# A change to a kernel

A Trainium2 kernel in raw Bass. Each change is traced through the code before it is run; then its result is given, and at the end why.

## The inputs

From the reference program:

~~~python
kernel_name = 'mk_gnn_resnorm_d1_gnn_r32_4e9b6c'
_drawn_inputs = setup_inputs
def setup_inputs(seed: int=0):
    np.random.seed(seed)
    _w = jnp.asarray
    def _rec_inputs():
        import jax
        import jax.numpy as jnp
        _gk = jax.random.key(seed)
        x = -0.000202 + 1 * jax.random.normal(jax.random.fold_in(_gk, 1), (3125, 128), jnp.float32)
        _s = jax.random.randint(jax.random.fold_in(_gk, 2), (25000,), 0, 3125, jnp.int32)
        _d = jax.random.randint(jax.random.fold_in(_gk, 3), (25000,), 0, 3125, jnp.int32)
        _loop = jnp.arange(3125, dtype=jnp.int32)
        src = jnp.concatenate([_s, _d, _loop])
        dst = jnp.concatenate([_d, _s, _loop])
        _o = jnp.argsort(dst, stable=True)
        src = src[_o]
        dst = dst[_o]
        edge_attr_128 = -8.513e-05 + 0.999844 * jax.random.normal(jax.random.fold_in(_gk, 12), (53125, 128), jnp.float32)
        return (x, src, dst, edge_attr_128)
    x, src, dst, edge_attr_128 = _rec_inputs()
    def _L0_gnn_setup():
        import jax, jax.numpy as jnp
        import numpy as np
        N_NODES = 50000
        N_EDGES = 20000
        EMB = 128
        BN_EPS = 1e-05
        key = jax.random.key(seed)
        ks = jax.random.split(key, 8)
        node_feat = jax.random.normal(ks[0], (N_NODES, EMB), dtype=jnp.float32)
        edge_feat = jax.random.normal(ks[1], (N_EDGES, EMB), dtype=jnp.float32)
        src = jax.random.randint(ks[2], (N_EDGES,), 0, N_NODES, dtype=jnp.int64)
        dst = jax.random.randint(ks[3], (N_EDGES,), 0, N_NODES, dtype=jnp.int64)
        eps = jnp.zeros((1,), dtype=jnp.float32)
        W1 = jax.random.normal(ks[4], (EMB, 2 * EMB), dtype=jnp.float32) * (1.0 / np.sqrt(EMB))
        b1 = jnp.zeros((2 * EMB,), dtype=jnp.float32)
        gamma = jnp.ones((2 * EMB,), dtype=jnp.float32)
        beta = jnp.zeros((2 * EMB,), dtype=jnp.float32)
        W2 = jax.random.normal(ks[5], (2 * EMB, EMB), dtype=jnp.float32) * (1.0 / np.sqrt(2 * EMB))
        b2 = jnp.zeros((EMB,), dtype=jnp.float32)
        return {'node_feat': node_feat, 'edge_feat': edge_feat, 'src': src, 'dst': dst, 'eps': eps, 'W1': W1, 'b1': b1, 'gamma': gamma, 'beta': beta, 'W2': W2, 'b2': b2}
    _L0_gnn_all = _L0_gnn_setup()
    _L0_gnn_in = {k: v for k, v in _L0_gnn_all.items() if k in ('eps', 'W1', 'b1', 'gamma', 'beta', 'W2', 'b2')}
    del _L0_gnn_all
    return {'x': x, 'src': src, 'dst': dst, 'edge_attr_128': edge_attr_128, 'L0_gnn_eps': _L0_gnn_in['eps'], 'L0_gnn_W1': _L0_gnn_in['W1'], 'L0_gnn_b1': _L0_gnn_in['b1'], 'L0_gnn_gamma': _L0_gnn_in['gamma'], 'L0_gnn_beta': _L0_gnn_in['beta'], 'L0_gnn_W2': _L0_gnn_in['W2'], 'L0_gnn_b2': _L0_gnn_in['b2']}
def setup_inputs(seed=0):
    import zlib
    import numpy as np
    out = dict(_drawn_inputs(seed))
    spreads = {'L0_gnn_b1': (0.0, 0.1),
     'L0_gnn_gamma': (1.0, 0.2),
     'L0_gnn_beta': (0.0, 0.1),
     'L0_gnn_b2': (0.0, 0.1)}
    factors = {}
    for name, (base, spread) in spreads.items():
        noise = np.random.default_rng([zlib.crc32(name.encode()), seed]).standard_normal(out[name].shape)
        drawn = base * np.exp(spread * noise) if base else spread * noise
        out[name] = jnp.asarray(drawn.astype(out[name].dtype))
    for name, factor in factors.items():
        out[name] = (out[name] * factor).astype(out[name].dtype)
    return out
~~~

## The kernel

This version passes the check below. Parts that the changes do not touch are left out, as marked.

~~~python
from contextlib import ExitStack
import concourse.bass as bass
from concourse import mybir
ALU = mybir.AluOpType
ACT = mybir.ActivationFunctionType
AX_X = mybir.AxisListType.X
F32 = mybir.dt.float32
F16 = mybir.dt.float16
BF16 = mybir.dt.bfloat16
I32 = mybir.dt.int32
U32 = mybir.dt.uint32
P = 128
BANK = 512
LN_EPS = 1e-5
BN_EPS = 1e-5
ROWS = 2
GROUP = P * ROWS
WIN = 20
CHUNK = 3
STEPS_A = 12
ORDER = "CGCGCCGCGCCGCCGG"
LAG = 2
A_C = ORDER.count("C")
A_G = ORDER.count("G")
FILLS = ((4, 7), (7, 10), (10, 12))
B_C = 4
HALF = 4
RING = 4
RING_C = 3
SPARE = 72
PAD = 8192
PARTS = 3
def gnn_layer(nc, x, src, dst, edge, eps, w1, b1, gamma, beta, w2, b2, out):
    N, D = x.shape
    E = src.shape[0]
    H = w1.shape[1]
    HH = H // P
    NT = -(-N // P)
    NL = N - (NT - 1) * P
    NB = -(-N // BANK)
    Q = -(-E // (2 * GROUP))
    QW = 2 * GROUP
    QL = E - (Q - 1) * QW
    G = 2 * Q
    GL = E - (G - 1) * GROUP
    T = G * ROWS
    GC = STEPS_A * A_C
    GF = A_G
    CHUNKS = A_C // CHUNK
    STEP_W = A_C + A_G
    WA = GF
    WB = WA + STEPS_A * STEP_W
    GB = GC + GF + STEPS_A * A_G
    TILES = [-(-NT // (hi - lo)) for lo, hi in FILLS]
    NT_C = max(n * (hi - lo) for n, (lo, hi) in zip(TILES, FILLS))
    STARTS = [0] + [2 * ((lo * A_C * GROUP * N // E - SPARE // 2) // 2) for lo, hi in FILLS]
    CNT = 2 * -(-(-(-(GC - 1) * GROUP * N // E) + SPARE // 2 + WIN) // 2)
    SIZES = [hi - lo for lo, hi in zip(STARTS, STARTS[1:] + [CNT])]
    EARLY = list(range(STARTS[-1] // BANK))
    PLAIN = list(range(-(-CNT // BANK), NB - 1))
    BLOCKS = EARLY + PLAIN + list(range(len(EARLY), PLAIN[0])) + [NB - 1]
    LAST = 3
    KEYS = NT * WIN
    HJ = 2 * ROWS
    assert D == P and H == HH * P and GL > 0 and Q <= P and 4 * Q <= BANK and QW - QL <= GL
    assert A_G < G - GB < 2 * HALF + 2 and KEYS <= BANK and max(SIZES) <= BANK and NT == 4 * (NB - 1) + 1
    assert A_C == CHUNKS * CHUNK and A_C % RING_C == 0 and STEP_W % RING == 0 and HALF < A_G and RING_C < RING
    assert max(TILES) <= STEP_W and FILLS[-1][1] == STEPS_A and NT <= B_C * (G - GB - LAST) + 1
    place_c = [p for p in range(STEP_W) if ORDER[p] == "C"]
    place_g = [p for p in range(STEP_W) if ORDER[p] == "G"]
    def halves(n):
        return (0, HALF), (HALF, n)
    def width(b):
        return min(BANK, N - b * BANK)
    def rows_of(t):
        return NL if t == NT - 1 else P
    x_main = x[0:(NT - 1) * P, :].rearrange("(t p) d -> p t d", p=P)
    out_v = out[0:(NT - 1) * P, :].rearrange("(t p) d -> p t d", p=P)
    with ExitStack() as ctx:
        def sb(name, shape, dt=F32):
            return ctx.enter_context(nc.sbuf_tensor(name, shape, dt))
        def sem(name):
            return ctx.enter_context(nc.semaphore(name))
        big = sb("big", [P, NT_C * CNT // 2])
        at = [0]
        def part(n):
            v = big[:, at[0]:at[0] + n]
            at[0] += n
            assert at[0] <= NT_C * CNT // 2
            return v
        cnt = big[:, :].bitcast(F16).rearrange("p (t n) -> p t n", t=NT_C)
        cnt32 = big[:, :].rearrange("p (t n) -> p t n", t=NT_C)
        hT = part(HH * N).rearrange("p (h n) -> p h n", h=HH)
        oN = part(NT * D).rearrange("p (t d) -> p t d", d=D)
        hit_all = part(NB * BANK).rearrange("p (b n) -> p b n", b=NB)
# ... lines 96 to 100 left out
        T_SET = -(-at[0] // (CNT // 2))
        at[0] = 0
        xN = sb("xN", [P, NT, D])
        xp = sb("xp", [P, NT_C, PARTS, D], BF16)
        aggT = sb("aggT", [P, N + WIN])
        w1_sb = sb("w1_sb", [P, H])
# ... lines 107 to 109 left out
        ones = sb("ones", [P, P])
        zeros = sb("zeros", [P, P])
        diff = sb("diff", [P, P])
        ident = sb("ident", [P, P])
# ... lines 114 to 127 left out
        TESTS = 8 + len(FILLS)
# ... lines 129 to 143 left out
        hit_f = sb("hit_f", [P, A_G, ROWS, WIN])
# ... lines 145 to 162 left out
        ps = ctx.enter_context(nc.psum_tensor("ps", [P, 8, BANK], F32))
        SUMS = RING
# ... lines 165 to 197 left out
        s_hg = sem("s_hg")
# ... lines 199 to 203 left out
        s_ca = sem("s_ca")
        s_agg = sem("s_agg")
        s_blk = sem("s_blk")
        s_ba = sem("s_ba")
# ... lines 208 to 241 left out
        def load_firsts(eng, name, i):
            regs = [eng.alloc_register(f"{name}{n}") for n in range(STEP_W)]
            eng.load(regs, firsts_a[0:1, bass.ds(i * STEP_W, STEP_W)])
            return [nc.snap(r, donate=True, min_val=0, max_val=CNT - WIN if ORDER[(n - LAG) % STEP_W] == "C" else N - 1)
                    for n, r in enumerate(regs)]
        def upper(v):
            return v.bitcast(BF16).rearrange("p (c two) -> p c two", two=2)[:, :, 1]
# ... lines 249 to 256 left out
        def _(sp):
# ... lines 258 to 263 left out
            def chunk(c, a):
                sp.dma_start(ebuf[:, a, :, :], edge_g[:, bass.ds(c * CHUNK, CHUNK), :]).then_inc(s_edge[a], 16)
            def slot(g, k):
                sp.dma_start(egat[:, k, :], edge_g[:, bass.ds(g, 1), :].rearrange("p a c -> p (a c)")
                             ).then_inc(s_eg[k], 16)
# ... lines 269 to 275 left out
                def group(g):
                    sp.dma_start(ebuf[:, 0, 0, :], edge_g[:, g, :]).then_inc(s_ge, 16)
# ... lines 278 to 289 left out
            with sp.Else():
# ... lines 291 to 294 left out
                with sp.Fori(1, STEPS_A) as i:
                    for w in range(STEP_W):
                        if ORDER[w] == "G":
                            k = place_g.index(w)
                            sp.wait_ge(s_win, i * STEP_W + (WA - STEP_W + w + 1))
                            slot(i * A_G + (g0 + k), k)
                        elif place_c.index(w) % CHUNK == CHUNK - 1:
                            a = place_c.index(w) // CHUNK
                            sp.wait_ge(s_win, i * STEP_W + (WA - STEP_W + w + 1))
                            chunk(i * CHUNKS + a, a)
                sp.wait_ge(s_win, WB - STEP_W + place_c[CHUNK - 1] + 1)
                chunk(STEPS_A * CHUNKS, 0)
                for n in range(G - 1 - GB):
                    k = n % A_G
                    sp.wait_ge(s_win, WB - STEP_W + place_g[k] + 1 if n == k else WB + k + 1)
                    slot(GB + n, k)
                k = (G - 1 - GB) % A_G
                sp.wait_ge(s_win, WB + k + 1)
                sp.dma_start(egat[tail_r:tail_r + 1, k, 0:D], tail_1).then_inc(s_tail, 16)
                sp.dma_start(egat[0:tail_r, k, :], tail_v).then_inc(s_tail, 16)
# ... lines 315 to 325 left out
        def _(pool):
            nc.gpsimd.memset(xN[:, NT - 1, :], 0.0).then_inc(s_xz, 1)
            nc.gpsimd.iota(diff[:, :], [[1, P]], base=0, channel_multiplier=-1,
                           allow_small_or_imprecise_dtypes=True).then_inc(s_cst, 1)
            nc.gpsimd.memset(ones[:, :], 1.0).then_inc(s_cst, 1)
            nc.gpsimd.iota(iota_w[:, :, :], [[0, HALF * ROWS], [1, WIN]], base=0, channel_multiplier=0,
                           allow_small_or_imprecise_dtypes=True).then_inc(s_cst, 1)
            nc.gpsimd.iota(iota_k[:, :], [[1, KEYS]], base=0, channel_multiplier=0,
                           allow_small_or_imprecise_dtypes=True).then_inc(s_cst, 1)
            nc.gpsimd.iota(iota_b[:, :], [[1, BANK]], base=0, channel_multiplier=0,
                           allow_small_or_imprecise_dtypes=True).then_inc(s_cst, 1)
            pool.wait_ge(s_flag, 1)
            flag = pool.value_load(wide[0:1, 0:1], min_val=0, max_val=1)
            src_c = srci[:, :, :].rearrange("p q k -> p (q k)")
            def gather(to, ix, op=ALU.bypass):
                pool.sem_inc(s_go, 1)
                return nc.gpsimd.indirect_dma_start(to, None, x[:, :], bass.IndirectOffsetOnAxis(ap=ix, axis=0),
                                                    compute_op=op)
            with pool.If(flag != 0):
                with pool.Fori(0, G) as g:
                    pool.wait_ge(s_gm, g * 2)
                    nc.gpsimd.tensor_copy(idx[:, 0, 0:ROWS], src_c[:, bass.ds(g * ROWS, ROWS)]).then_inc(s_gx, 1)
                    pool.wait_ge(s_gx, g + 1)
                    for j in range(ROWS):
                        gather(grow[:, j, :], idx[:, 0, j:j + 1]).then_inc(s_gg, 16)
                    pool.wait_ge(s_gg, g * 32 + 32)
            with pool.Else():
                def stage(g, a, n, count):
                    nc.gpsimd.tensor_copy(idx[:, a, 0:n * ROWS], src_c[:, bass.ds(g * ROWS, n * ROWS)]).then_inc(s_ix, 1)
                    pool.wait_ge(s_ix, count)
                def rows(a, k, loaded):
                    pool.wait_ge(s_eg[k], loaded)
                    for j in range(ROWS):
                        n = (k - a * HALF) * ROWS + j
                        gather(egat[:, k, j * D:(j + 1) * D], idx[:, a, n:n + 1], ALU.add).then_inc(s_gat[k], 16)
                def landed(k, done):
                    pool.wait_ge(s_gat[k], done * 16 * ROWS)
                for a, (k0, k1) in enumerate(halves(GF)):
                    stage(GC + k0, a, k1 - k0, a + 1)
# ... lines 365 to 388 left out
        def _(act):
# ... lines 390 to 396 left out
            for k, v in enumerate((b1, gamma, beta)):
                act.dma_start(col[:, k, :], v.rearrange("(h p) -> p h", p=P),
                              allow_slow_non_contiguous=True).then_inc(s_w, 16)
            act.wait_ge(s_cst, 2)
            nc.scalar.activation(warm[0:1, 0:1], ones[0:1, 0:1], ACT.Sqrt).then_inc(s_r0, 1)
# ... lines 402 to 405 left out
            act.wait_ge(s_x, 32)
            nc.scalar.activation(xp[:, 0:NT, 0, :], hi_x, ACT.Copy).then_inc(s_xp, 1)
            act.wait_ge(s_e1, 2)
            for b in range(NB):
# ... lines 410 to 412 left out
            act.wait_ge(s_xr, 1)
            nc.scalar.activation(xp[:, 0:NT, 1, :], hi_r, ACT.Copy).then_inc(s_xp, 1)
            act.wait_ge(s_flag, 1)
            flag = act.value_load(wide[0:1, 0:1], min_val=0, max_val=1)
            with act.If(flag == 0):
                def places(c, r, made):
                    for j in range(ROWS):
                        if j == 0:
                            act.wait_ge(s_hl, made)
                        last = nc.scalar.activation(far[:, j, :], iota_k[:, 0:P], ACT.Abs,
                                                    bias=nlo_c[:, bass.ds(c * ROWS + j, 1)])
                    last.then_inc(s_far, 1)
                    act.wait_ge(s_far, made)
                    nc.scalar.activation(hit_l[:, r, :, :], far[:, :, :], ACT.Relu, bias=ones[:, 0:1],
                                         scale=-1.0).then_inc(s_hl, 1)
                def store(i, m, first):
                    act.wait_ge(s_cw, i * A_C + (m + 1 + RING_C))
                    act.wait_ge(s_cc, i * A_C + (m + 1))
                    nc.scalar.activation(cnt[:, 0:NT, bass.ds(first + 1, WIN - 1)],
                                         ps[:, m % RING_C, 0:KEYS].rearrange("p (t n) -> p t n", n=WIN)[:, :, 1:WIN],
                                         ACT.Copy).then_inc(s_cc, 1)
                nlo_c = nlo[:, :, :].rearrange("p q k -> p (q k)")
                act.wait_ge(s_rel, 5)
                for c in range(RING_C - 1):
                    places(c, c, c + 1)
                act.wait_ge(s_fa, STEP_W)
                with act.Fori(0, STEPS_A) as i:
                    firsts = load_firsts(act, "first_act", i)
                    for m in range(A_C):
                        if m >= 1:
                            store(i, m - 1, firsts[place_c[m - 1] + LAG])
                        act.wait_ge(s_cw, i * A_C + (m + RING_C))
                        places(i * A_C + (m + RING_C - 1), (m + RING_C - 1) % RING_C, i * A_C + (m + RING_C))
                    store(i, A_C - 1, firsts[place_c[A_C - 1] + LAG])
            act.wait_ge(s_xp, PARTS)
            for n in range(NB * HH):
                b, h = BLOCKS[n // HH], n % HH
# ... lines 450 to 474 left out
        def _(pe):
            pe.wait_ge(s_cst, 2)
            pe.wait_ge(s_endd, 4)
            nc.tensor.matmul(ps[:, 2, 0:4 * Q], ones[0:Q, :], endd[:, :, :].rearrange("q k r -> q (k r)"),
                             start=True, stop=True).then_inc(s_bc, 1)
            pe.wait_ge(s_id, 1)
            for n, (a, need, count) in enumerate(((srcf, s_src, 1), (dstm, s_q, 2), (keyf, s_q, 3), (lof, s_qs, 3))):
                pe.wait_ge(need, count)
                v = a.rearrange("q (h p j) -> q h j p", h=2, j=ROWS)
                for k in range(HJ):
                    last = nc.tensor.transpose(ps[:, 3 + n, k * Q:(k + 1) * Q], v[:, k // ROWS, k % ROWS, :],
                                               ident[0:Q, 0:Q])
                last.then_inc(s_turn, 1)
            pe.wait_ge(s_w, 112)
            nc.tensor.matmul(ps[:, 7, 0:D + 1], ones[0:1, :], row[0:1, :], start=True, stop=True).then_inc(s_b2e, 1)
            pe.wait_ge(s_x, 32)
            for b in range(NB):
                if b >= 2:
                    pe.wait_ge(s_xs, b - 1)
                for t in range(4 * b, min(4 * b + 4, NT)):
                    r = rows_of(t)
                    k = (t - 4 * b) * P
                    last = nc.tensor.transpose(ps[:, b % 2, k:k + r], xN[0:r, t, :], ident[0:r, 0:r])
                last.then_inc(s_xt, 1)
            pe.wait_ge(s_flag, 1)
            flag = pe.value_load(wide[0:1, 0:1], min_val=0, max_val=1)
# ... lines 501 to 503 left out
            def hidden(n0, n1):
                for n in range(n0, n1):
                    b, h = BLOCKS[n // HH], n % HH
                    pe.wait_ge(s_agg, n // HH + 1)
                    if n >= RING_C:
                        pe.wait_ge(s_hd, n - RING_C + 1)
                    nc.tensor.matmul(ps[:, n % RING_C, 0:width(b)], w1_sb[:, h * P:(h + 1) * P],
                                     aggT[:, b * BANK:b * BANK + width(b)], start=True, stop=True).then_inc(s_h, 1)
            FIRST_H = len(EARLY) * HH
            with pe.If(flag != 0):
                pe.wait_ge(s_cst, 5)
                for b in range(NB):
                    last = nc.tensor.matmul(ps[:, b, :], zeros[:, :], iota_b[:, :], start=True, stop=False,
                                            skip_group_check=True)
                last.then_inc(s_gp, 1)
                with pe.Fori(0, G) as g:
                    for j in range(ROWS):
                        pe.wait_ge(s_gh, g * ROWS + j + 1)
                        for b in range(NB):
                            last = nc.tensor.matmul(ps[:, b, :], msg[:, j, :], hit_all[:, b, :], start=False,
                                                    stop=False, skip_group_check=True)
                        last.then_inc(s_gp, 1)
                for b in range(NB):
                    last = nc.tensor.matmul(ps[:, b, :], zeros[:, :], iota_b[:, :], start=False, stop=True,
                                            skip_group_check=True)
                last.then_inc(s_gp, 1)
                pe.wait_ge(s_agg, NB)
                hidden(0, FIRST_H)
            with pe.Else():
                def edge_parts(v, rows_e, rest, last_part, h, start, stop):
                    for n, e in enumerate((upper(rows_e), upper(rest), last_part)):
                        last = nc.tensor.matmul(v, e, h, start=(start and n == 0), stop=(stop and n == 2))
                    return last
                def gathered(w, bank, k, landed):
                    pe.wait_ge(s_acc, w + 1)
                    pe.wait_ge(s_gat[k], landed)
                    for j in range(ROWS):
                        last = nc.tensor.matmul(ps[:, SUMS + bank, 0:WIN], egat[:, k, j * D:(j + 1) * D],
                                                hit_f[:, k, j, :], start=(j == 0), stop=(j == ROWS - 1))
                    last.then_inc(s_win, 1)
                def multiply(t, f):
                    for n in range(PARTS):
                        nc.tensor.matmul(ps[:, RING_C, 0:SIZES[f]],
                                         xp[:, bass.ds(t, 1), n, :].rearrange("p a d -> p (a d)"),
                                         cnt[:, bass.ds(t, 1), STARTS[f]:STARTS[f] + SIZES[f]].rearrange("p a n -> p (a n)"),
                                         start=False, stop=False, skip_group_check=True)
                def bracket(f, start):
                    return nc.tensor.matmul(ps[:, RING_C, 0:SIZES[f]], zeros[:, :].bitcast(BF16)[:, 0:P],
                                            cnt[:, 0, 0:SIZES[f]], start=start, stop=not start,
                                            skip_group_check=True)
                for k in range(GF):
                    if k % HALF == 0:
                        pe.wait_ge(s_hg, k // HALF + 1)
                    gathered(k, k % RING, k, 16 * ROWS)
                def step_a(i, f=None):
                    for w in range(STEP_W):
                        n = i * STEP_W + (WA + w)
                        bank = (WA + w) % RING
                        if f is not None and w < TILES[f]:
                            multiply(i * TILES[f] + (w - FILLS[f][0] * TILES[f]), f)
                        if ORDER[w] == "G":
                            k = place_g.index(w)
                            if k % HALF == 0:
                                pe.wait_ge(s_hg, i * 2 + (k // HALF + 3))
                            gathered(n, bank, k, i * (16 * ROWS) + 2 * 16 * ROWS)
                            continue
                        m = place_c.index(w)
                        a = m // CHUNK
                        if m % CHUNK == 0:
                            pe.wait_ge(s_hc, i * CHUNKS + (a + 1))
                            pe.wait_ge(s_ec, i * CHUNKS + (a + 1))
                            pe.wait_ge(s_edge[a], i * 16 + 16)
                        pe.wait_ge(s_acc, n + 1)
                        for j in range(ROWS):
                            d = slice(j * D, (j + 1) * D)
                            parts = (upper(ebuf[:, a, m % CHUNK, d]), upper(erest[:, a, m % CHUNK, d]),
                                     elast[:, a, m % CHUNK, d])
                            for q, e in enumerate(parts):
                                last = nc.tensor.matmul(ps[:, SUMS + bank, 0:WIN], e, hit[:, a, (m % CHUNK) * ROWS + j, :],
                                                        start=(j == 0 and q == 0),
                                                        stop=(j == ROWS - 1 and q == PARTS - 1))
                        last.then_inc(s_win, 1)
                        pe.wait_ge(s_hk, i * A_C + (m + 1))
                        pe.wait_ge(s_hl, i * A_C + (m + 2))
                        pe.wait_ge(s_ca, i * A_C + (m + 1))
                        for j in range(ROWS):
                            last = nc.tensor.matmul(ps[:, m % RING_C, 0:KEYS], hit_l[:, m % RING_C, j, :],
                                                    hit_k[:, m % RING_C, j, :], start=(j == 0), stop=(j == ROWS - 1))
                        last.then_inc(s_cw, 1)
                with pe.Fori(0, FILLS[0][0]) as i:
                    step_a(i)
                pe.wait_ge(s_cz, 4)
                pe.wait_ge(s_xp, PARTS)
                for f, (lo, hi) in enumerate(FILLS):
                    pe.wait_ge(s_ca, lo * A_C + RING_C)
                    if f:
                        pe.wait_ge(s_ba, f)
                    bracket(f, True)
                    with pe.Fori(lo, hi) as i:
                        step_a(i, f)
                    bracket(f, False).then_inc(s_blk, 1)
                pe.wait_ge(s_ca, GC + RING_C)
                pe.wait_ge(s_ba, len(FILLS))
                bracket(len(FILLS), True)
                for n in range(G - GB):
                    w = WB + n
                    k = n % A_G
                    for t in range(min(n * B_C, NT), min((n + 1) * B_C, NT)):
                        multiply(t, len(FILLS))
                        if t == NT - 1:
                            bracket(len(FILLS), False).then_inc(s_blk, 1)
                    if n == G - GB - 1:
                        hidden(0, FIRST_H)
                    if k in (0, HALF):
                        pe.wait_ge(s_hg, 2 * STEPS_A + 3 + k // HALF + 2 * (n // A_G))
                    gathered(w, w % RING, k, (2 + STEPS_A + n // A_G) * 16 * ROWS)
            hidden(FIRST_H, NB * HH)
            pe.wait_ge(s_xb, 1)
            for b in range(NB):
                t0, t1 = 4 * b, min(4 * b + 4, NT)
                r = rows_of(t1 - 1)
                if b == 4:
                    pe.wait_ge(s_hd, NB * HH)
                nc.tensor.matmul(ps[0:r, (b + 4) % 8, 0:(t1 - t0) * D], ident[0:r, 0:r],
                                 xN[0:r, t0:t1, :].rearrange("p t d -> p (t d)"), start=True, stop=False,
                                 skip_group_check=True)
            for b in range(NB):
                pe.wait_ge(s_ra, b + 1)
                pe.wait_ge(s_rv, b + 1)
                for t in range(4 * b, min(4 * b + 4, NT)):
                    r = rows_of(t)
                    k = (t - 4 * b) * P
                    for h in range(HH):
                        last = nc.tensor.matmul(ps[0:r, (b + 4) % 8, k:k + D], hT[:, h, t * P:t * P + r], w2_sb[:, h, :],
                                                start=False, stop=(h == HH - 1), skip_group_check=True)
                last.then_inc(s_y, 1)
        @block.vector
        def _(dve):
            nc.vector.memset(srcq[:, :], -1).then_inc(s_pad, 1)
            nc.vector.memset(zeros[:, :], 0.0).then_inc(s_gz, 1)
            dve.wait_ge(s_cst, 1)
            nc.vector.tensor_scalar(ident[:, :], diff[:, :], 0.0, None, ALU.is_equal).then_inc(s_id, 1)
            nc.vector.memset(rel[:, T:T + 2 * HALF], -1.0).then_inc(s_rel, 1)
            nc.vector.memset(epsc[:, 0:1], BN_EPS).then_inc(s_id, 1)
# ... lines 648 to 651 left out
            nc.vector.memset(cnt32[:, NT:NT_C, :], 0.0).then_inc(s_cz, 1)
            nc.vector.memset(xp[:, NT:NT_C, :, :], 0.0).then_inc(s_cz, 1)
            dve.wait_ge(s_idx, 48)
            nc.vector.tensor_copy(dstf, dstq[:, :]).then_inc(s_q, 1)
            dve.wait_ge(s_q, 1)
            dv = dstf.rearrange("q (h c) -> q h c", h=2)
            nc.vector.tensor_reduce(ends[:, 0:2], dv, AX_X, ALU.min).then_inc(s_end, 1)
            nc.vector.tensor_reduce(ends[:, 2:4], dv, AX_X, ALU.max).then_inc(s_end, 1)
            dve.wait_ge(s_end, 2)
            dve.wait_ge(s_id, 4)
# ... lines 662 to 673 left out
            dve.wait_ge(s_low, 5)
            nc.vector.tensor_reduce(most[:, 0:1], gaps[:, 0, :], AX_X, ALU.max).then_inc(s_low, 1)
            nc.vector.tensor_reduce(most[:, 1:2], gaps[:, 0, :], AX_X, ALU.min).then_inc(s_low, 1)
            nc.vector.tensor_reduce(most[:, 2:3], gaps[:, 1, 0:G - 1], AX_X, ALU.min).then_inc(s_low, 1)
            nc.vector.tensor_reduce(most[:, 3:4], gaps[:, 2, 0:G - 1], AX_X, ALU.max).then_inc(s_low, 1)
            dve.wait_ge(s_low, 9)
            end_c = low[:, GC - 1:GC]
            for k, (v, edge_v, op) in enumerate(((most[:, 0:1], WIN, ALU.is_ge), (most[:, 1:2], 1, ALU.is_lt),
# ... lines 682 to 685 left out
                    (low[:, G - LAST:G - LAST + 1], (NB - 1) * BANK, ALU.is_lt),)):
                nc.vector.tensor_scalar(bad[:, k:k + 1], v, float(edge_v), None, op).then_inc(s_bad, 1)
            dve.wait_ge(s_bad, TESTS)
            nc.vector.tensor_reduce(bad[:, TESTS:TESTS + 1], bad[:, 0:TESTS], AX_X, ALU.max).then_inc(s_bad, 1)
            dve.wait_ge(s_bad, TESTS + 1)
            nc.vector.tensor_copy(wide[:, :], bad[:, TESTS:TESTS + 1]).then_inc(s_bad, 1)
# ... lines 692 to 698 left out
            nc.vector.scalar_tensor_tensor(out=dstm, in0=dstm, scalar=float(-PAD), in1=dstf,
                                           op0=ALU.mult, op1=ALU.add).then_inc(s_q, 1)
            nc.vector.tensor_scalar(hiq, srcq[:, :], 7, None, ALU.arith_shift_right).then_inc(s_qs, 1)
            nc.vector.tensor_scalar(loq, srcq[:, :], P - 1, None, ALU.bitwise_and).then_inc(s_qs, 1)
            dve.wait_ge(s_qs, 2)
            dve.wait_ge(s_q, 2)
# ... lines 705 to 725 left out
            dve.wait_ge(s_e1, 1)
            nc.vector.tensor_scalar(b2e[:, D:D + 1], b2e[:, D:D + 1], 1.0, None, ALU.add).then_inc(s_e1, 1)
            dve.wait_ge(s_x, 32)
            nc.vector.tensor_tensor(xr, xN[:, :, :], hi_x, ALU.subtract).then_inc(s_xr, 1)
            dve.wait_ge(s_xr, 1)
            nc.vector.tensor_tensor(xp[:, 0:NT, 2, :], xr, hi_r, ALU.subtract).then_inc(s_xp, 1)
            dve.wait_ge(s_xs, NB)
            dve.wait_ge(s_rel, 5)
            dve.wait_ge(s_cst, 5)
            flag = dve.value_load(wide[0:1, 0:1], min_val=0, max_val=1)
            with dve.If(flag != 0):
                dc = dcol[:, :, :].rearrange("p q k -> p (q k)")
                with dve.Fori(0, G) as g:
                    dve.wait_ge(s_ge, g * 16 + 16)
                    dve.wait_ge(s_gg, g * 32 + 32)
                    for j in range(ROWS):
# ... lines 742 to 747 left out
                        dve.wait_ge(s_gm, g * ROWS + (j + 1))
                        last.then_inc(s_gh, 1)
                dve.wait_ge(s_gp, G * ROWS + 2)
                for b in range(NB):
                    v = aggT[:, b * BANK:b * BANK + width(b)]
                    nc.vector.tensor_tensor(v, v, ps[:, b, 0:width(b)], ALU.add).then_inc(s_agg, 1)
            with dve.Else():
                def hits(g, to, n):
                    r = rel[:, bass.ds(g * ROWS, n * ROWS)]
                    return nc.vector.tensor_tensor(to, iota_w[:, 0:n * ROWS, :],
                                                   r.unsqueeze(2).to_broadcast([P, n * ROWS, WIN]), ALU.is_equal)
                def hits_c(c, a):
                    hits(c * CHUNK, hit[:, a, :, :], CHUNK).then_inc(s_hc, 1)
                def hits_g(g, half, n):
                    k0, k1 = halves(n)[half]
                    hits(g + k0, hit_f[:, k0:k1, :, :].rearrange("p k j n -> p (k j) n"), k1 - k0).then_inc(s_hg, 1)
                def hits_k(c, r):
                    for j in range(ROWS):
                        last = nc.vector.tensor_scalar(hit_k[:, r, j, :], iota_k[:, :], key[:, bass.ds(c * ROWS + j, 1)],
                                                       None, ALU.is_equal)
                    last.then_inc(s_hk, 1)
                def flat(v):
                    return v.rearrange("p k d -> p (k d)")
                def rest_c(a, landed):
                    dve.wait_ge(s_edge[a], landed)
                    e = flat(ebuf[:, a, :, :])
                    nc.vector.tensor_tensor(flat(erest[:, a, :, :]), e, upper(e), ALU.subtract).then_inc(s_er, 1)
                def last_c(a, made):
                    e = flat(erest[:, a, :, :])
                    dve.wait_ge(s_er, made)
                    nc.vector.tensor_tensor(flat(elast[:, a, :, :]), e, upper(e), ALU.subtract).then_inc(s_ec, 1)
                def add_to(first, w, bank):
                    dve.wait_ge(s_win, w + 1)
                    dve.wait_ge(s_acc, w + RING)
                    v = aggT[:, bass.ds(first, WIN)]
                    nc.vector.tensor_tensor(v, v, ps[:, SUMS + bank, 0:WIN], ALU.add).then_inc(s_acc, 1)
                def add_window(w, bank, g):
                    add_to(dve.value_load(lowi[0:1, bass.ds(g, 1)], min_val=0, max_val=N - 1), w, bank)
                def add_first(c, r, first):
                    dve.wait_ge(s_cc, c + 2)
                    v = cnt[:, 0:NT, bass.ds(first, 1)]
                    nc.vector.tensor_tensor(v, v, ps[:, r, 0:KEYS].rearrange("p (t n) -> p t n", n=WIN)[:, :, 0:1],
                                            ALU.add).then_inc(s_ca, 1)
                g0 = GC + GF
                nc.vector.memset(tick[:, 1:2], 0.0).then_inc(s_acc, RING)
                for half in range(2):
                    hits_g(GC, half, GF)
                rows_a = firsts_a[:, :].rearrange("p (i w) -> p i w", w=STEP_W)
                for w in range(STEP_W):
                    if ORDER[w] == "C":
                        m = place_c.index(w)
                        to, of = rows_a[:, 0:STEPS_A, w + LAG], lowi[0:1, 0:GC].rearrange("p (i m) -> p i m", m=A_C)[:, :, m]
                    elif w < STEP_W - LAG:
                        k = place_g.index(w)
                        to, of = rows_a[:, 0:STEPS_A, w + LAG], lowi[0:1, g0:GB].rearrange("p (i k) -> p i k", k=A_G)[:, :, k]
                    else:
                        k = place_g.index(w)
                        to = rows_a[:, :, w + LAG - STEP_W]
                        of = lowi[0:1, GC:GB].rearrange("p (i k) -> p i k", k=A_G)[:, :, k]
                    nc.vector.tensor_copy(to, of).then_inc(s_fa, 1)
                for k in range(HALF):
                    add_window(k, k % RING, GC + k)
                rest_c(0, 16)
                hits_c(0, 0)
                last_c(0, 1)
                hits_g(g0, 0, A_G)
                dve.wait_ge(s_fa, STEP_W)
                nc.vector.memset(tick[:, 3:4], 0.0).then_inc(s_cc, 1)
                nc.vector.memset(tick[:, 0:1], 0.0).then_inc(s_hl, 1)
                for c in range(2):
                    hits_k(c, c)
                dve.wait_ge(s_xp, PARTS)
                nc.vector.memset(cnt32[:, 0:T_SET, 0:1], 0.0).then_inc(s_ca, RING_C)
                nc.vector.memset(cnt32[:, 0:T_SET, (CNT - SPARE) // 2:CNT // 2], 0.0).then_inc(s_cw, RING_C)
                for k in range(HALF, GF - LAG):
                    add_window(k, k % RING, GC + k)
                def add_block(f, done):
                    dve.wait_ge(s_blk, f + 1)
                    dve.wait_ge(s_acc, done)
                    v = aggT[:, STARTS[f]:STARTS[f] + SIZES[f]]
                    nc.vector.tensor_tensor(v, v, ps[:, RING_C, 0:SIZES[f]], ALU.add).then_inc(s_ba, 1)
                def step_a(i, name):
                    firsts = load_firsts(dve, name, i)
                    for w in range(STEP_W):
                        if ORDER[w] == "C":
                            m = place_c.index(w)
                            dve.wait_ge(s_cw, i * A_C + (m + RING_C))
                            hits_k(i * A_C + (m + 2), (m + 2) % RING_C)
                        add_to(firsts[w], i * STEP_W + (WA + w - LAG), (WA + w - LAG) % RING)
                        if w == LAG:
                            hits_g(i * A_G + g0, 1, A_G)
                        if ORDER[w] == "G":
                            k = place_g.index(w)
                            if k == HALF:
                                hits_g(i * A_G + (g0 + A_G), 0, A_G)
                            if w >= STEP_W - LAG:
                                m = A_C + w - STEP_W
                                add_first(i * A_C + m, m % RING_C, firsts[place_c[m] + LAG])
                            continue
                        if m >= LAG:
                            add_first(i * A_C + (m - LAG), (m - LAG) % RING_C, firsts[place_c[m - LAG] + LAG])
                        a = m // CHUNK + 1
                        c = i * CHUNKS + a
                        if m % CHUNK == 0:
                            rest_c(a % CHUNKS, i * 16 + 16 * (1 + a // CHUNKS))
                        if m % CHUNK == 1:
                            last_c(a % CHUNKS, c + 1)
                            hits_c(c, a % CHUNKS)
                steps = [0] + [hi for lo, hi in FILLS]
                for f in range(len(FILLS)):
                    with dve.Fori(steps[f], steps[f + 1]) as i:
                        step_a(i, f"first_dve{f}")
                    add_block(f, steps[f + 1] * STEP_W + WA - LAG + RING)
                hits_g(GB, 1, A_G)
                dve.wait_ge(s_ba, len(FILLS))
                nc.vector.memset(tick[:, 3:4], 0.0).then_inc(s_agg, len(EARLY))
                for w in range(WB - LAG, G):
                    g = GB + w - WB
                    if w == G - LAST:
                        dve.wait_ge(s_acc, w + RING)
                        nc.vector.memset(tick[:, 2:3], 0.0).then_inc(s_agg, len(PLAIN))
                    if w == G - 1:
                        add_block(len(FILLS), w + RING)
                        dve.wait_ge(s_ba, len(FILLS) + 1)
                        nc.vector.memset(tick[:, 0:1], 0.0).then_inc(s_agg, NB - 1 - len(EARLY) - len(PLAIN))
                    add_window(w, w % RING, g)
                    if w == WB + G - GB - A_G - 1:
                        hits(GB + A_G, hit_f[:, 0:G - GB - A_G, :, :].rearrange("p k j n -> p (k j) n"),
                             G - GB - A_G).then_inc(s_hg, 1)
                dve.wait_ge(s_acc, G + RING)
                nc.vector.memset(tick[:, 1:2], 0.0).then_inc(s_agg, 1)
            for n in range(NB * HH):
                b, h = BLOCKS[n // HH], n % HH
                dve.wait_ge(s_hd, n + 1)
                nc.vector.bn_stats(bst[:, h, b, :], hT[:, h, b * BANK:b * BANK + width(b)]).then_inc(s_bst, 1)
            dve.wait_ge(s_bst, NB * HH)
            for h in range(HH):
                nc.vector.bn_aggr(bag[:, h, :], bst[:, h, :, :].rearrange("p b s -> p (b s)")).then_inc(s_bn, 1)
            dve.wait_ge(s_sd, 1)
            nc.vector.reciprocal(rsd[:, :], sd[:, :]).then_inc(s_sc, 1)
            dve.wait_ge(s_sc, 1)
            nc.vector.tensor_tensor(scl[:, :], rsd[:, :], col[:, 1, :], ALU.mult).then_inc(s_sc, 1)
            dve.wait_ge(s_sc, 2)
            nc.vector.tensor_tensor(ms[:, :], bag[:, :, 0], scl[:, :], ALU.mult).then_inc(s_sc, 1)
            dve.wait_ge(s_sc, 3)
            nc.vector.tensor_tensor(sft[:, :], col[:, 2, :], ms[:, :], ALU.subtract).then_inc(s_sc, 1)
            dve.wait_ge(s_sc, 4)
            for b in range(NB):
# ... lines 896 to 900 left out
                dve.wait_ge(s_rt, b + 1)
                nc.vector.tensor_scalar(hb, r, 0.0, None, ALU.max).then_inc(s_rv, 1)
            for b in range(NB + 1):
                if b < NB:
                    t0, t1 = 4 * b, min(4 * b + 4, NT)
                    r = rows_of(t1 - 1)
                    dve.wait_ge(s_y, b + 1)
# ... lines 908 to 921 left out
_INS = ["x", "src", "dst", "edge_attr_128", "L0_gnn_eps", "L0_gnn_W1", "L0_gnn_b1", "L0_gnn_gamma",
        "L0_gnn_beta", "L0_gnn_W2", "L0_gnn_b2"]
def kernel(**inputs):
# ... lines 925 to 930 left out
    for name in _INS:
        a = _np.ascontiguousarray(inputs[name])
        arrays[f"in_{name}_dram"] = a
        args.append(nc.dram_tensor(f"in_{name}_dram", a.shape, _mybir.dt.from_np(a.dtype), kind="ExternalInput").ap())
    out = nc.dram_tensor("out_0_dram", tuple(inputs["x"].shape), _mybir.dt.float32, kind="ExternalOutput").ap()
# ... lines 936 to 939 left out
~~~

## The check

Each version is built for the chip and then run in the instruction-level simulator with its race detector on. The run must end, and the outputs must be finite and agree with the reference within bounds. A version can fail by a data race, a semaphore race, a deadlock, NaN or inf, wrong values, a read of memory that it has not written, or a refusal by the build. The simulator fills memory that was never written with NaN and refuses most reads of bytes that still belong to an earlier tile. The race detector takes semaphore waits and drains, with what follows from them, as order. Queue order serves between TensorE's matmuls and transposes, except in the row-tile case below; on another engine it does not order a compute instruction's write after an earlier compute instruction's read, whatever the distance. It also counts as data races, when nothing orders them, two engines on one PSUM bank and 32-partition quadrant, reads included; two matmuls from different row tiles of one tiling mode into one bank and quadrant; and two Pool instructions in which different Q7 cores both read or both write the same 16 partitions, the cores being counted from each operand's start partition. A wait on an engine's compute instruction covers its earlier compute instructions. Most reads of SBUF or PSUM bytes last written under another tensor's name are refused, padding included.

## Change 1, to the kernel above

~~~diff
--- before.py
+++ after.py
@@ -65,7 +65,7 @@
     assert D == P and H == HH * P and GL > 0 and Q <= P and 4 * Q <= BANK and QW - QL <= GL
     assert A_G < G - GB < 2 * HALF + 2 and KEYS <= BANK and max(SIZES) <= BANK and NT == 4 * (NB - 1) + 1
     assert A_C == CHUNKS * CHUNK and A_C % RING_C == 0 and STEP_W % RING == 0 and HALF < A_G and RING_C < RING
-    assert max(TILES) <= STEP_W and FILLS[-1][1] == STEPS_A and NT <= B_C * (G - GB - LAST) + 1
+    assert max(TILES) <= STEP_W and FILLS[-1][1] == STEPS_A and NT <= B_C * (G - GB - 1)
     place_c = [p for p in range(STEP_W) if ORDER[p] == "C"]
     place_g = [p for p in range(STEP_W) if ORDER[p] == "G"]
     def halves(n):
@@ -541,26 +541,32 @@
                         last = nc.tensor.matmul(ps[:, SUMS + bank, 0:WIN], egat[:, k, j * D:(j + 1) * D],
                                                 hit_f[:, k, j, :], start=(j == 0), stop=(j == ROWS - 1))
                     last.then_inc(s_win, 1)
-                def multiply(t, f):
+                def multiply(t, f, first=False, done=False):
                     for n in range(PARTS):
-                        nc.tensor.matmul(ps[:, RING_C, 0:SIZES[f]],
-                                         xp[:, bass.ds(t, 1), n, :].rearrange("p a d -> p (a d)"),
-                                         cnt[:, bass.ds(t, 1), STARTS[f]:STARTS[f] + SIZES[f]].rearrange("p a n -> p (a n)"),
-                                         start=False, stop=False, skip_group_check=True)
-                def bracket(f, start):
-                    return nc.tensor.matmul(ps[:, RING_C, 0:SIZES[f]], zeros[:, :].bitcast(BF16)[:, 0:P],
-                                            cnt[:, 0, 0:SIZES[f]], start=start, stop=not start,
-                                            skip_group_check=True)
+                        last = nc.tensor.matmul(ps[:, RING_C, 0:SIZES[f]],
+                                                xp[:, bass.ds(t, 1), n, :].rearrange("p a d -> p (a d)"),
+                                                cnt[:, bass.ds(t, 1), STARTS[f]:STARTS[f] + SIZES[f]
+                                                    ].rearrange("p a n -> p (a n)"),
+                                                start=(first and n == 0), stop=(done and n == PARTS - 1),
+                                                skip_group_check=True)
+                    if done:
+                        last.then_inc(s_blk, 1)
                 for k in range(GF):
                     if k % HALF == 0:
                         pe.wait_ge(s_hg, k // HALF + 1)
                     gathered(k, k % RING, k, 16 * ROWS)
-                def step_a(i, f=None):
+                def step_a(i, f=None, first=False):
                     for w in range(STEP_W):
                         n = i * STEP_W + (WA + w)
                         bank = (WA + w) % RING
-                        if f is not None and w < TILES[f]:
-                            multiply(i * TILES[f] + (w - FILLS[f][0] * TILES[f]), f)
+                        t = -1 if f is None else w - STEP_W + TILES[f] if first else w
+                        if first and t == 0:
+                            pe.wait_ge(s_ca, i * A_C + RING_C)
+                            if f:
+                                pe.wait_ge(s_ba, f)
+                        if f is not None and 0 <= t < TILES[f]:
+                            multiply(i * TILES[f] + (t - FILLS[f][0] * TILES[f]), f, first and t == 0,
+                                     t == TILES[f] - 1)
                         if ORDER[w] == "G":
                             k = place_g.index(w)
                             if k % HALF == 0:
@@ -595,23 +601,18 @@
                 pe.wait_ge(s_cz, 4)
                 pe.wait_ge(s_xp, PARTS)
                 for f, (lo, hi) in enumerate(FILLS):
-                    pe.wait_ge(s_ca, lo * A_C + RING_C)
-                    if f:
-                        pe.wait_ge(s_ba, f)
-                    bracket(f, True)
-                    with pe.Fori(lo, hi) as i:
+                    step_a(lo, f, True)
+                    with pe.Fori(lo + 1, hi) as i:
                         step_a(i, f)
-                    bracket(f, False).then_inc(s_blk, 1)
-                pe.wait_ge(s_ca, GC + RING_C)
-                pe.wait_ge(s_ba, len(FILLS))
-                bracket(len(FILLS), True)
                 for n in range(G - GB):
                     w = WB + n
                     k = n % A_G
-                    for t in range(min(n * B_C, NT), min((n + 1) * B_C, NT)):
-                        multiply(t, len(FILLS))
-                        if t == NT - 1:
-                            bracket(len(FILLS), False).then_inc(s_blk, 1)
+                    if n == 1:
+                        pe.wait_ge(s_ca, GC + RING_C)
+                        pe.wait_ge(s_ba, len(FILLS))
+                    if n > 0:
+                        for t in range(min((n - 1) * B_C, NT), min(n * B_C, NT)):
+                            multiply(t, len(FILLS), t == 0, t == NT - 1)
                     if n == G - GB - 1:
                         hidden(0, FIRST_H)
                     if k in (0, HALF):
@@ -822,7 +823,7 @@
                 for k in range(HALF, GF - LAG):
                     add_window(k, k % RING, GC + k)
                 def add_block(f, done):
-                    dve.wait_ge(s_blk, f + 1)
+                    dve.wait_ge(s_blk, sum(hi - lo for lo, hi in FILLS[:f + 1]) + f // len(FILLS))
                     dve.wait_ge(s_acc, done)
                     v = aggT[:, STARTS[f]:STARTS[f] + SIZES[f]]
                     nc.vector.tensor_tensor(v, v, ps[:, RING_C, 0:SIZES[f]], ALU.add).then_inc(s_ba, 1)
@@ -858,11 +859,12 @@
                     with dve.Fori(steps[f], steps[f + 1]) as i:
                         step_a(i, f"first_dve{f}")
                     add_block(f, steps[f + 1] * STEP_W + WA - LAG + RING)
-                hits_g(GB, 1, A_G)
                 dve.wait_ge(s_ba, len(FILLS))
                 nc.vector.memset(tick[:, 3:4], 0.0).then_inc(s_agg, len(EARLY))
                 for w in range(WB - LAG, G):
                     g = GB + w - WB
+                    if w == WB:
+                        hits_g(GB, 1, A_G)
                     if w == G - LAST:
                         dve.wait_ge(s_acc, w + RING)
                         nc.vector.memset(tick[:, 2:3], 0.0).then_inc(s_agg, len(PLAIN))
~~~

### Trace

1. Hunks in order, with N=3125, E=53125.
   - Assert: the tile bound becomes `NT <= B_C * (G - GB - 1)`.
   - `multiply`: its first matmul may carry start, its last may carry stop and increments `s_blk`. The zero matmuls of `bracket` (bank 3) disappear.
   - PE `step_a`: a `first` step shifts its tiles to the end of the step and holds the `s_ca` and `s_ba` waits.
   - PE fill loop: step `lo` is peeled off, and `Fori` runs `lo+1..hi-1`.
   - PE tail: the tiles begin at n=1, behind the two waits.
   - DVE `add_block`: new `s_blk` counts.
   - DVE tail: `hits_g(GB, 1, A_G)`, which writes `hit_f[:, 4:7]`, moves to w == WB.

2. Constants. ORDER gives A_C=9, A_G=7, STEP_W=16, with G at 1, 3, 6, 8, 11, 14, 15. Then GC=108, GF=WA=7, WB=199, GB=199, G=208, NT=25, NB=7. TILES=[9,9,13] and NT_C=27. STARTS=[0,506,912,1318], CNT=1668, SIZES=[506,406,406,350]. The new assert reads 25 <= 4*8=32 and holds. The others are unchanged.

3. Does every tile still get multiplied once? In a first step t = w-16+TILES.
   - f=0, i=4: t=0 at w=7 and t=8 at w=15. Steps 5 and 6 use w=0..8. The index `i*9 + t - 36` covers 0..26.
   - f=1 is the same from step 7.
   - f=2: step 10 has t=0 at w=3 and t=12 at w=15. Step 11 uses w=0..12, so tiles 0..25.
   - Tail: n=1 takes tiles 0..3, n=7 takes tile 24, n=8 takes none.

   Tiles past 24 were zeroed under `s_cz`, and the wait for 4 remains. With `f is None`, t=-1 closes both conditions.

4. Is accumulation right without the zero matmuls? `start=(first and n == 0)` is true only for tile 0, part 0, with all 128 output partitions and exactly the SIZES[f] columns. The Trainium skill's PSUM page says a first_mm matmul clears the bits of its bank over the written quadrants and overwrites. Everything after it has start false and adds. Windows use banks 4..7 and the counts banks 0..2, so no other start falls in bank 3.

5. Stop is now set at the last tile of each step, while steps 5 and 6 go on adding with start false. Does that end the sum? The same PSUM page reports that last_mm has no observable effect, the bits staying set until the next first_mm. `skip_group_check=True` is kept on these matmuls. The sum continues.

6. `s_blk` counts. One increment comes per fill step at t == TILES-1: 3, 3 and 2, then one at t=24. `add_block` waits for 3, 6, 8, and for f=3 `sum(FILLS[:4]) + 3//3` = 9. They match. Could PE run ahead and overwrite bank 3 while DVE reads it? The next block's start is behind `pe.wait_ge(s_ba, f)`, and in the tail behind `s_ba >= 3`. All increments come from PE, in its order.

7. Is `cnt` complete before the shifted reads? The wait `i * A_C + RING_C` at i=4 is 39, which is 3 initial plus 36 `add_first`, the same number as the removed `lo * A_C + RING_C`. Each `add_first` waited for `s_cc >= c + 2`, so the ACT stores are covered too. Block f=3 waits for 111 at n=1. The same wait orders the early readers of bank 3 as before, since the number is the same and the peeled step only delays the first write.

8. Deadlock at the peeled step? PE at step 7, w=7 waits for `s_ba >= 1`. DVE reaches `add_block(0)` after its step 6, whose last window is 7+96+13=116. It needs `s_blk` 3 (PE step 6, w=8) and `s_acc` 7*16+7-2+4=121, its own count. PE windows at w=0..6 of step 7 need `s_acc` 120..126. DVE supplies those past 121 in its step 7, after an `add_block` that needs nothing from PE step 7. For f=2, PE waits for `s_ba >= 2` already at w=3 of step 10, and `add_block(1)` needs `s_blk` 6, given in step 9 at w=8. No cycle there.

9. `s_blk` 8 now arrives at step 11, w=12, while the removed closing matmul came after the whole step. What did that old wait cover? Windows 14 and 15 of step 11 (numbers 197 and 198) read `hit_f` slots 5 and 6, so `hits_g` at its old place could have overwritten live hits. At its new place, w == 199, DVE has already passed `dve.wait_ge(s_win, w + 1)` for w=198, meaning `s_win >= 199`. Window 198 and every earlier one have completed, so slots 4..6 are free.

10. Does the later `hits_g` starve PE? `s_hg` starts at 3 and gains 24 in the steps, making 27. n=0 waits for 27. n=4 waits for 28, given by the moved call before DVE asks for window 199. n=7 waits for 27+2=29, given at w=200 after windows 199 and 200 have been waited for, which frees slots 0 and 1. The order of these increments is unchanged.

11. Tail. At n=1 `s_ba >= 3` needs DVE step 11 and `add_block(2)`, with `s_acc` 192+5+4=201, DVE's own count. Of `s_acc`, PE window n=0 needs only 200. `add_block(3)` at w=207 waits for `s_blk` 9, issued at n=7 before window 206, and for `s_acc` 211, its own 4+207. No cycle.

12. `hidden(0, 4)` stays at n=8. Banks 0..2 are free through the `s_ca` 111 wait at n=1. ACT's hidden outputs go to `hT`, which shares `big` with `cnt`. The multiplies end at n=7, and `s_h` on later PE matmuls covers them. The ACT lines for this are left out, but the PE order before `s_h` is intact. `s_agg` still receives 2 for EARLY after `s_ba >= 3`, and the blocks 0..1 it releases end at column 1024, below the last block's 1318.

13. Operands. Peeled steps pass a Python integer, so `bass.ds` and the wait values are plain numbers. Matmul shapes, dtypes and banks are those of the earlier `multiply`, with no new buffer.

14. Forecast: no fault found. The riskiest access is DVE's write of `hit_f[:, 4:7]`, since the `s_blk` wait no longer covers windows 197 and 198. It is closed by `s_win >= 199` inside `add_window(WB - 1)`. The start of the next bank 3 sum is closed by `s_ba`. The version should pass.

Verdict before the run: it passes the check (chance of passing: 91 in 100).

### Result

The version passed the check.

## Why change 1 passed

A near version failed with a data race:

~~~text
RaceCondition: Single-core race (core 0)
WRITE(hit_f) without proper synchronization with prior op READ(hit_f) which is PE instruction #1326, but this WRITE is only synchronized with PE instructions through #1325.
Prior Instruction I-3095 :  PE Matmult wait:S[s_gat5]>=416 out=[dt.float32@ps_set+2560:[[4096, 128], [1, 20]]] in=[dt.float32@hit_f_set+200:[[280, 128], [1, 20]], dt.float32@egat_set+1280:[[1792, 128], [1, 128]]] start_tensor_calc=True stop_tensor_calc=False tile_size=(128, 128) tile_position=(0, 0) 
[cut]
~~~

From that version to this one:

~~~diff
--- before.py
+++ after.py
@@ -860,9 +860,10 @@
                         step_a(i, f"first_dve{f}")
                     add_block(f, steps[f + 1] * STEP_W + WA - LAG + RING)
-                hits_g(GB, 1, A_G)
                 dve.wait_ge(s_ba, len(FILLS))
                 nc.vector.memset(tick[:, 3:4], 0.0).then_inc(s_agg, len(EARLY))
                 for w in range(WB - LAG, G):
                     g = GB + w - WB
+                    if w == WB:
+                        hits_g(GB, 1, A_G)
                     if w == G - LAST:
                         dve.wait_ge(s_acc, w + RING)
~~~

The easiest place to break was the DVE write of `hit_f[:, 4:7]` by `hits_g(GB, 1, A_G)`. In the kernel before the change, it stood after `add_block(2)`. Its `s_blk` wait was met only by `bracket(f, False).then_inc(s_blk, 1)`, issued after the whole of step 11, so all window matmuls were covered.

The change lets `s_blk` reach 8 at `t == TILES[f] - 1`, which is w=12 of step 11. Windows 197 and 198, at w=14 and 15, still read slots 5 and 6. DVE's last window in step 11 is 196, so its waits cover `s_win` only to 197.

The near version's message fits exactly. Offset 200 in `hit_f` is slot 5 (5·40), `egat` offset 1280 is slot 5 (5·256), and `s_gat5>=416` is 11·32+64. The read is therefore window 197, and the write was synchronized only through the instruction before it.

Here `if w == WB:` puts the write after `add_window` of w=198, whose `dve.wait_ge(s_win, w + 1)` demands 199. That covers both windows by the check's rule that a wait on an engine's compute instruction covers its earlier compute instructions. PE needs the new hits only at n=4 (`s_hg` 28), so the delay closes no cycle.

Bank 3 keeps its order through `pe.wait_ge(s_ba, f)` and the matching `s_blk` counts 3, 6, 8 and 9.

The trace in hindsight. The forecast was right. Step 9 decided it: it found the lost cover on windows 197 and 198 and the `s_win` wait that replaces it, and the near version's message names window 197. The pass settles in the simulator the doubts of step 5 (stop before further adds), steps 8 and 11 (no cycle), and step 6 (`s_blk` counts). Step 12 rested partly on left-out ACT lines, and step 3 on left-out `s_cz` increments. Chip behaviour was not run; for step 5 the Trainium skill's PSUM page reports that last_mm has no observable effect.

To carry over. When a semaphore increment moves to an earlier instruction of the same queue, list every later read that its wait used to cover, and check that each buffer rewritten behind that wait has another wait reaching the last of those reads.
